# A change to a kernel

A Trainium2 kernel in raw Bass. Each change is traced through the code before it is run; then its result is given, and at the end why.

## The inputs

The reference program's inputs, by name, type and shape:

~~~text
L0_attn_x: float32 [1, 2048, 128]
L0_attn_Wq: float32 [128, 128]
L0_attn_bq: float32 [128]
L0_attn_Wk: float32 [128, 128]
L0_attn_bk: float32 [128]
L0_attn_Wv: float32 [128, 128]
L0_attn_bv: float32 [128]
L0_attn_Wo: float32 [128, 128]
L0_attn_bo: float32 [128]
L0_ffn_router_w: float32 [8, 128]
L0_ffn_expert_gate: float32 [8, 128, 256]
L0_ffn_expert_up: float32 [8, 128, 256]
L0_ffn_expert_down: float32 [8, 256, 128]
L0_ffn_shared_gate: float32 [128, 256]
L0_ffn_shared_up: float32 [128, 256]
L0_ffn_shared_down: float32 [256, 128]
~~~

## The kernel

This version passes the check below. Parts that the changes do not touch are left out, as marked.

~~~python
import struct
from contextlib import ExitStack
from itertools import combinations
import concourse.bass as bass
from concourse import mybir
F32 = mybir.dt.float32
BF16 = mybir.dt.bfloat16
F16 = mybir.dt.float16
I32 = mybir.dt.int32
ALU = mybir.AluOpType
ACT = mybir.ActivationFunctionType
AX = mybir.AxisListType
P = 128
BLK = 512
TPB = BLK // P
MASKED = -1.0e30
MINUS_ONES = struct.unpack('<f', bytes.fromhex('80bf80bf'))[0]
LN_EPS = 1e-5
PARTS = 3
LEAD = (12000, 11000, 8000, 8000)
PATIENCE = 0
HOLD = 15
EAGER = 6
LATENCY = 350
SPLIT_MAXIMA = 1600
PLACE_MAXIMA = 3000
JOB_COLUMNS = 60
SWITCH = 107
LAST_RATE = 1.3
PREPARE = ("x_in", "q_in", "k_in", "v_in")
START = (0, 2, 0, 6)
EXPERT_LOADS_AT = 5
SPREAD = (1, 1, 1, 2)
RING = 8
ROUTE_AT = 41
ORDER_AFTER = 4
EXPERTS_AT = 52
EARLY = 12
AHEAD = 4
GATHER_AHEAD = 4
FILL = (1, 3, 5, 3, 1)
SHARED_OUT_AT = 11
RETURN_AT = 11
MOMENTS_AT = 9
def make_plan(NB, G):
# ... lines 46 to 50 left out
    for B, g, t, c, hp in jobs:
        done.append(done[-1] + width(B, t, c) + JOB_COLUMNS)
    step_end, at = {}, 0
# ... lines 54 to 59 left out
    for B in range(NB):
# ... lines 61 to 83 left out
    clock = {"tensor": 0.0, "vector": 0.0, "scalar": 0.0}
    slots, ring, exp_done, max_ready, max_placed = [0.0, 0.0], [0.0] * 3, {}, {}, {}
    plan, job, turns, rows = [], 0, 0, P
    def switch(kind):
        nonlocal rows
        last, rows = rows, 64 if kind in ("scores", "probs") else 32 if kind == "values" else P
        return SWITCH if rows != last else 0
    def start_of(item):
        if item[0] == "scores":
            return max(clock["tensor"], slots[item[1] % 2])
        if item[0] == "values":
            return max(clock["tensor"], exp_done[item[2:]])
        if item[0] == "maxrows":
            return max(clock["tensor"], max_ready[item[1]], ring[turns % 3])
        if item[0] == "probs":
            s = G * item[2] + item[3]
            in_place = max_placed[s] if s in max_placed else max(max_ready[s], clock["tensor"]) + PLACE_MAXIMA
            return max(clock["tensor"], ring[turns % 3], ring[(turns + 1) % 3], in_place)
        if item[0] in costs:
            return max(clock["tensor"], ring[turns % 3])
        return clock["tensor"]
    def put(item):
        nonlocal job, turns
        kind = item[0]
        clock["tensor"] = start_of(item)
        if kind in costs or kind in ("scores", "probs", "values"):
            clock["tensor"] += switch(kind)
        plan.append(item)
        if kind == "scores":
            _, m, B, g, t, c, hp = item
            w = width(B, t, c)
            clock["tensor"] += 0.42 * w + 85 * (c == B)
            slots[m % 2] = clock["vector"] = max(clock["vector"], clock["tensor"] + LATENCY) + 2.08 * w + 64
            job += 1
            if job in step_end:
                put(("maxima", step_end[job]))
        elif kind == "maxima":
            clock["vector"] += 100
            max_ready[item[1]] = clock["vector"] + SPLIT_MAXIMA
        elif kind == "probs":
            w = BLK - P * max(0, item[4] - TPB * item[2])
            clock["tensor"] += 0.84 * w
            for _ in range(2):
                clock["scalar"] = max(clock["scalar"], clock["tensor"] + LATENCY) + 0.83 * w + 52
                ring[turns % 3] = clock["scalar"] + 60
                turns += 1
            exp_done[item[2:5]] = clock["scalar"] + LATENCY + (600 if item[4] >= TPB * item[2] else 0)
        elif kind == "values":
            clock["tensor"] += 1.67 * (BLK - P * max(0, item[4] - TPB * item[2]))
        elif kind in costs:
            tensor, reader, read, after = costs[kind]
            clock["tensor"] += tensor
            clock[reader] = max(clock[reader], clock["tensor"] + LATENCY) + read
            ring[turns % 3] = clock[reader] + 60
            clock[reader] += after
            turns += 1
            if kind in ("q_in", "k_in"):
                clock["scalar"] = max(clock["scalar"], clock["tensor"]) + 571
            if kind == "maxrows":
                max_placed[item[1]] = clock["tensor"] + PLACE_MAXIMA
                max_ready.pop(item[1])
        elif kind == "keep":
            clock["scalar"] += 478
        elif kind == "norm1":
            clock["vector"] += 260
# ... lines 149 to 173 left out
def block_kernel(nc, x, Wq, bq, Wk, bk, Wv, bv, Wo, bo, router_w, w_gate, w_up, w_down,
                 s_gate, s_up, s_down, out):
    _, T, D = x.shape
    H, HD = 16, 8
    G = H // 4
    NB, NT = T // BLK, T // P
    E, _, FF = w_gate.shape
    FC = FF // P
    NE = E + 1
    WAVES = ((0, NB - 1), (NB - 1, NB))
# ... lines 184 to 193 left out
    SCALE = float(HD) ** -0.5
    HALF = H // 2
    PRODUCTS = [(a, r) for a in reversed(range(PARTS)) for r in reversed(range(PARTS)) if a or r]
    HALVES = (slice(0, 64), slice(64, P))
    MAIN, REST = 0, 1
    VC = HD + 1
    assert D == P and H * HD == D and len(PRODUCTS) == HD and HD * HD == 64
    def head(g, i):
        return 2 * g + i // 2 + HALF * (i % 2)
    plan, tail = make_plan(NB, G)
    n_units = 2 * sum(1 for i in plan if i[0] == "probs")
    def experts(w):
        lo, hi = sorted_tiles[w]
        steps = []
        for k in range(lo - AHEAD - GATHER_AHEAD, hi + 1):
            step = [(kind, k + lag) for kind, lag in (("gather", AHEAD + GATHER_AHEAD), ("sorted_in", AHEAD), ("gate_up", AHEAD - 1),
                                                      ("hid_turn", 0), ("expert_out", -1)) if lo <= k + lag < hi]
            steps.append(step)
        return steps
# ... lines 213 to 227 left out
    filler = first_wave + [[it] for it in shared[:before_mine]]
    def fill(n):
        for _ in range(n):
            if filler:
                moe.extend(filler.pop(0))
# ... lines 233 to 265 left out
    for n, it in enumerate(plan):
# ... lines 267 to 277 left out
        elif it[0] == "shared":
            choices = [(0, 1), (2, 3)]
        else:
            continue
        mine = min(choices, key=lambda c: max(given.get(b, -1) for b in c))
        if it[0] == "probs":
            mine = sorted(mine, key=lambda b: given.get(b, -1))
            for i, b in enumerate(mine):
                unit = ("probs", 2 * it[1] + i)
                bank_of[unit] = b
                held_before[unit] = [holder[b]] if b in holder else []
                holder[b], given[b] = unit, n + i / 2
            continue
        bank_of[it] = mine[0]
        held_before[it] = sorted({holder[b] for b in mine if b in holder})
        for b in mine:
            holder[b], given[b] = it, n
    def upto(kind, item):
        return [it for it in plan if it[0] == kind].index(item) + 1
    ctx = ExitStack()
    with ctx:
        def sb(name, shape, dt):
            return ctx.enter_context(nc.sbuf_tensor(name, shape, dt))
        def sem(name):
            return ctx.enter_context(nc.semaphore(name))
        ident = sb("ident", [P, P], F32)
        ident_wide = sb("ident_wide", [P, 2 * P], BF16)
        mask_wide = sb("mask_wide", [P, P + 64], BF16)
        ident_bf = ident_wide[:, 64:64 + P]
        x_sb = sb("x_sb", [P, NT, D], F32)
        xT = sb("xT", [P, 2, BLK], F32)
        wT = sb("wT", [P, 4, D], F32)
        rT = sb("rT", [P, E], F32)
        bias_qk = sb("bias_qk", [P, 2], F32)
        bias_vo = sb("bias_vo", [P, 2, D], F32)
        qk_f = sb("qk_f", [P, 2, 2, BLK], F32)
        qk_parts = sb("qk_parts", [P, 2, 2, PARTS, BLK], BF16)
        q_stack = sb("q_stack", [P, 2, 2, HALF, BLK], BF16)
        k_stack = sb("k_stack", [P, NB, 2, HALF, BLK], BF16)
        v_aug = sb("v_aug", [P, NT, H * VC + 32 - VC], F32)
        probs = sb("probs", [P, RING, BLK], F32)
        part_max = sb("part_max", [P, 2, TPB, 4, NB], F32)
        row_max = sb("row_max", [P, 2, TPB, 4], F32)
        max_parts = sb("max_parts", [P, 2, TPB, 2, PARTS, 2], BF16)
        max_rows = sb("max_rows", [PARTS * 4, 2, BLK], BF16)
        oT = sb("oT", [P, 2, G, BLK], F32)
        w_nat = oT[:, 0, 0, :].rearrange("p (i d) -> p i d", i=4)
        r_nat = oT[0:E, 0, 1, 0:D]
        denom_inv = sb("denom_inv", [P, H], F32)
        o_norm = sb("o_norm", [P, 2, H, HD], F32)
        o_normT = sb("o_normT", [P, 2, P], F32)
        stats = sb("stats", [P, TPB, 6], F32)
        moments1 = sb("moments1", [P, TPB, 2], F32)
        rstd1 = sb("rstd1", [P, TPB], F32)
        minus_half = sb("minus_half", [P, NT - TPB], F32)
        w_gu = sb("w_gu", [P, NE, 2 * FF], F32)
        wd = sb("wd", [P, NE, FC, D], F32)
        x1T = [xT[:, 0, :], xT[:, 1, :], qk_f[:, 0, 0, :], qk_f[:, 0, 1, :]]
        xs = qk_f[:, 1, 0, :].rearrange("p (t d) -> p t d", t=TPB)
        logits = sb("logits", [P, TPB, E], F32)
        top = sb("top", [P, TPB], F32)
        best = sb("best", [P, TPB], F32)
        order = sb("order", [P, E], F32)
        score = sb("score", [P, TPB], F32)
        hot = sb("hot", [P, NT, E], BF16)
        hot_before = sb("hot_before", [P, NT + len(WAVES), E], BF16)
        after_q = q_stack[:, (NB - 1) % 2 ^ 1, :, :, :].rearrange("p m h t -> p (m h t)").bitcast(F32)
        after_parts = qk_parts[:, :, :, :, :].rearrange("p s b a t -> p (s b a t)").bitcast(F32)
        after_k = k_stack[:, :, :, :, :].rearrange("p b m h t -> p (b m h t)").bitcast(F32)
        def carve(region, shapes):
            at, made = 0, []
            for *shape, dt in shapes:
                n = 1
                for d in shape:
                    n *= d
                words = (n + 1) // 2 if dt in (F16, BF16) else n
                words += -words % 8
                view = region[:, at:at + words]
                view = view if dt == F32 else view.bitcast(dt)
                view = view[:, 0:n]
                names = "abc"[:len(shape)]
# ... lines 359 to 374 left out
        xs_dram = nc.dram_tensor("xs_dram", (T, D), F32, kind="Internal").ap()
        sorted_dram = [nc.dram_tensor(f"sorted_dram{w}", ((b - a) * P, D), F32, kind="Internal").ap()
                       for w, (a, b) in enumerate(sorted_tiles)]
        score_ps = ctx.enter_context(nc.psum_tensor("score_ps", [P, 2, 2, BLK], F32))
        ring_ps = ctx.enter_context(nc.psum_tensor("ring_ps", [P, 3, BLK], F32))
        out_ps = ctx.enter_context(nc.psum_tensor("out_ps", [P, BLK], F32))
        def bank(it, half=0):
            b = bank_of[it] + half
            if b < 4:
                return score_ps[:, b // 2, b % 2, :]
            return ring_ps[:, b - 4, :] if b < 7 else out_ps[:, :]
# ... lines 386 to 391 left out
        pool_step = sem("pool_step")
# ... lines 393 to 413 left out
        scores_read = sem("scores_read")
# ... lines 415 to 475 left out
        def of_wave(signals, k):
            w = wave_of(k)
            return signals[w], k - sorted_tiles[w][0]
# ... lines 479 to 481 left out
        STACKED = 16 * len(PRODUCTS)
        units_before = {B: sum(2 for it in plan if it[0] == "probs" and it[2] < B) for B in range(NB + 1)}
        def last_quad(s):
            B, g = divmod(s, G)
            return next(it[1:] for it in plan if it[0] == "values" and it[2:] == (B, g, TPB * (B + 1) - 1))
        @block.sync
        def _(sp):
            sp.dma_start(x_sb[:, 0:TPB, :], x_tiles[:, 0:TPB, :]).then_inc(x_loaded[0], 16)
            sp.dma_start(w_nat[:, 1, :], Wk).then_inc(qk_loaded, 16)
            for half in HALVES:
                sp.dma_start(bias_qk[half, 1:2], bk[half].rearrange("(h d) -> d h", d=HD),
                            allow_slow_non_contiguous=True).then_inc(bias_qk_loaded, 16)
            sp.dma_start(w_nat[:, 3, :], Wo).then_inc(vor_loaded, 16)
            sp.dma_start(r_nat, router_w).then_inc(vor_loaded, 16)
            for b in range(1, NB):
                sp.dma_start(x_sb[:, TPB * b:TPB * b + TPB, :],
                             x_tiles[:, TPB * b:TPB * b + TPB, :]).then_inc(x_loaded[b], 16)
            def stack(side, b, part):
                to = (q_stack, k_stack)[side]
                at = b % 2 if side == 0 else b
                parts = qk_parts[:, side, b % 2, part, :]
                if part == PARTS - 1:
                    sp.wait_ge(first_part_kept, 2 * b + side + 1)
                else:
                    sp.wait_ge((q_split, k_split)[side], (PARTS - 1) * b + PARTS - 1 - part)
                if side == 0 and b >= 2:
                    sp.wait_ge(exp_in_ready, units_before[b - 1])
                for p, product in enumerate(PRODUCTS):
                    if product[side] == part:
                        sp.dma_start(to[p:P:HD, at, MAIN, :, :], parts).then_inc((q_stacked, k_stacked)[side][b], 16)
                if part == 0:
                    sp.wait_ge((q_filled, k_filled)[side], (min(b, 1), b)[side] + 1)
                    sp.dma_start(to[0:P:HD, at, REST, :, :], parts).then_inc((q_lows_stacked, k_lows_stacked)[side][b], 16)
            def stack_block(b):
                for part in reversed(range(PARTS)):
                    for side in range(2):
                        stack(side, b, part)
            def load_expert(e):
                for half, (w, shared) in enumerate(((w_gate, s_gate), (w_up, s_up))):
                    sp.dma_start(w_gu[:, e, half * FF:(half + 1) * FF], w[e] if e < E else shared).then_inc(moe_loaded, 16)
                sp.dma_start(wd[:, e, :, :], (w_down[e] if e < E else s_down).rearrange("(c p) d -> p c d", p=P)
                             ).then_inc(moe_loaded, 16)
# ... lines 524 to 552 left out
                    sp.dma_start(out_tiles[:, TPB * b:TPB * b + TPB, :],
                                 y_out[:, TPB * b:TPB * b + TPB, :]).then_inc(y_stored, 16)
                elif it[0] == "last_norm":
                    T0 = it[1]
                    sp.wait_ge(last_y_ready, T0 - (NT - TPB) + 1)
                    sp.dma_start(out_tiles[:, T0, :], y_out[:, T0, :]).then_inc(y_stored, 16)
            sp.wait_ge(y_stored, 16 * (NB - 1 + TPB))
        @block.gpsimd
        def _(pool):
            chain = [0]
            def link(ins):
                chain[0] += 1
                ins.then_inc(maxima_step, 1)
                pool.wait_ge(maxima_step, chain[0])
            pool.memset(ident[:, :], 0.0).then_inc(pool_step, 1)
            pool.memset(mask_wide[:, :], 0.0).then_inc(pool_step, 1)
            pool.memset(ident_wide[:, :], 0.0).then_inc(pool_step, 1)
            pool.wait_ge(pool_step, 3)
            pool.affine_select(out=ident[:, :], in_=ident[:, :], compare_op=ALU.not_equal, fill=1.0,
                               base=0, pattern=[[-1, P]], channel_multiplier=1).then_inc(pool_step, 1)
            pool.wait_ge(pool_step, 4)
            pool.tensor_copy(ident_bf, ident[:, :]).then_inc(pool_step, 1)
            pool.affine_select(out=mask_wide[:, :], in_=mask_wide[:, :], compare_op=ALU.is_ge, fill=MASKED,
                               base=0, pattern=[[-1, P + 64]], channel_multiplier=1).then_inc(pool_step, 1)
            for i, bias in enumerate((bv, bo)):
                pool.dma_start(bias_vo[:, i, :], bias.rearrange("(a d) -> a d", a=1).to_broadcast([P, D])
                               ).then_inc(bias_vo_loaded, 16)
            pool.wait_ge(pool_step, 6)
            for b in range(NB):
                if b == 1:
                    pool.wait_ge(k_split, 2 * (PARTS - 1))
                    pool.memset(q_stack[:, 1, REST, :, :].bitcast(F32), 0.0).then_inc(q_filled, 1)
                    pool.wait_ge(q_filled, 2)
                pool.memset(k_stack[:, b, REST, :, :].bitcast(F32), MINUS_ONES).then_inc(k_filled, 1)
                pool.wait_ge(k_filled, b + 1)
                if b == 0:
                    pool.memset(v_aug[:, :, :], 1.0).then_inc(consts_ready, 1)
                    pool.wait_ge(consts_ready, 1)
            for e in range(E):
                pool.memset(order[:, e:e + 1], float(E - e)).then_inc(consts_ready, 1)
            for w, (a, b) in enumerate(tiles):
                pool.memset(hot_before[:, a + w, :], 0.0).then_inc(consts_ready, 1)
            steps = 6
            pool.memset(minus_half[:, :], -0.5).then_inc(pool_step, 1)
            steps += 1
            pool.wait_ge(pool_step, steps)
            pool.wait_ge(bias_vo_loaded, 32)
            for it in plan:
                kind = it[0]
                if kind == "v_in":
                    b = it[1]
                    pool.wait_ge(x_turned, b + 1)
                    here = x_sb[:, TPB * b:TPB * b + TPB, :]
                    pool.tensor_tensor(here, here, bias_vo[:, 1:2, :].to_broadcast([P, TPB, D]),
                                       ALU.add).then_inc(bo_added, 1)
                elif kind == "probs":
                    _, n, B, g, j, i = it
                    if i == 1 and j >= TPB * B:
                        pool.wait_ge(probs_ready, 2 * n + 2)
                        first = (2 * n - 2) % RING
                        square = probs[:, first:first + 4, 0:P]
                        pool.affine_select(out=square, in_=square, compare_op=ALU.is_ge, fill=0.0, base=0,
                                           pattern=[[0, 4], [1, P]], channel_multiplier=-1).then_inc(probs_masked, 1)
                elif kind == "maxima":
                    s = it[1]
# ... lines 618 to 634 left out
                elif kind == "mix_consts":
# ... lines 636 to 639 left out
                    pool.iota(column[:, :], [[1, P]], base=0, channel_multiplier=0,
                              allow_small_or_imprecise_dtypes=True).then_inc(mix_consts, 1)
                    pool.iota(tile_no[:, :], [[1, most_sorted]], base=0, channel_multiplier=0,
                              allow_small_or_imprecise_dtypes=True).then_inc(mix_consts, 1)
                    pool.iota(full_tiles[:, :], [[P, most_tiles]], base=0, channel_multiplier=0,
                              allow_small_or_imprecise_dtypes=True).then_inc(mix_consts, 1)
                    pool.iota(token[:, :], [[P, NT]], base=0, channel_multiplier=1,
                              allow_small_or_imprecise_dtypes=True).then_inc(mix_consts, 1)
                    pool.memset(lower[:, :, :], 1.0).then_inc(mix_consts, 1)
                    pool.memset(ones_bf[:, :], 1.0).then_inc(mix_consts, 1)
                    pool.wait_ge(mix_consts, 6)
                    pool.affine_select(out=earlier[:, :], in_=ones_bf[:, :], compare_op=ALU.is_ge, fill=0.0, base=-1,
                                       pattern=[[1, P]], channel_multiplier=-1).then_inc(mix_consts, 1)
                    pool.affine_select(out=lower[:, :, :], in_=lower[:, :, :], compare_op=ALU.is_ge, fill=0.0,
                                       base=-1, pattern=[[1, E], [-1, E]], channel_multiplier=0).then_inc(mix_consts, 1)
                elif kind == "route":
                    b = it[1]
# ... lines 657 to 660 left out
                    for t in range(TPB * b, TPB * b + TPB):
                        pool.tensor_tensor(hot_before[:, t + w + 1, :], hot_before[:, t + w, :], hot[:, t, :],
                                           ALU.add).then_inc(hot_summed, 1)
                        pool.wait_ge(hot_summed, t + 1)
                elif kind == "gather":
# ... lines 666 to 700 left out
        def _(act):
            act.dma_start(w_nat[:, 0, :], Wq).then_inc(qk_loaded, 16)
            for half in HALVES:
                act.dma_start(bias_qk[half, 0:1], bq[half].rearrange("(h d) -> d h", d=HD),
                             allow_slow_non_contiguous=True).then_inc(bias_qk_loaded, 16)
            act.dma_start(w_nat[:, 2, :], Wv).then_inc(vor_loaded, 16)
            act.wait_ge(w_turned, 1)
# ... lines 708 to 713 left out
            for it in plan:
# ... lines 715 to 719 left out
                elif kind in ("q_in", "k_in"):
                    b = it[1]
                    side = int(kind == "k_in")
                    act.wait_ge(qk_made, 2 * b + side + 1)
                    if b == 0:
                        act.wait_ge(bias_qk_loaded, 64)
                    if b >= 2:
                        act.wait_ge((q_stacked, k_stacked)[side][b - 2], STACKED)
                        act.wait_ge((q_lows_stacked, k_lows_stacked)[side][b - 2], 16)
                    act.activation(qk_parts[:, side, b % 2, PARTS - 1, :], bank(it), ACT.Identity,
                                   bias=bias_qk[:, side:side + 1]).then_inc(first_part_kept, 1)
                    if it == ("k_in", 0):
                        act.wait_ge(w_turned, 2)
                        act.activation(wT[:, 2:4, :], score_ps[:, 1, 0, 2 * D:4 * D].rearrange("p (i d) -> p i d", i=2),
                                       ACT.Copy).then_inc(w_kept, 1)
                        act.activation(rT[:, :], score_ps[:, 1, 1, 0:E], ACT.Copy).then_inc(w_kept, 1)
                elif kind == "probs":
                    _, n, B, g, j, i = it
                    w = BLK - P * max(0, j - TPB * B)
                    for u in (2 * n, 2 * n + 1):
# ... lines 740 to 742 left out
                        act.activation(probs[:, u % RING, 0:w], bank(("probs", u))[:, 0:w], ACT.Exp,
                                       scale=SCALE).then_inc(probs_ready, 1)
                elif kind == "maxrows":
                    s = it[1]
# ... lines 747 to 766 left out
                elif kind == "route":
                    b = it[1]
                    act.wait_ge(top_ready, b + 1)
                    act.activation(score[:, :], top[:, :], ACT.Tanh, scale=0.5).then_inc(score_tanh, 1)
                elif kind == "shared":
                    _, b, f = it
# ... lines 773 to 776 left out
                    act.activation(sig[:, r % 2, :], bank(it), ACT.Tanh,
                                   scale=0.5).then_inc(shared_tanh, 1)
                elif kind == "sorted_in" and wave_of(it[1]) == 1:
                    k = it[1]
# ... lines 781 to 783 left out
                elif kind == "expert_out" and wave_of(it[1]) == 1:
                    k = it[1]
                    act.wait_ge(expert_out_made, k + 1)
                    act.wait_ge(expert_out_stored[k % 4], 16 * (k // 4))
                    act.activation(x_out[:, k % 4, :], bank(it)[:, 0:D], ACT.Copy, scale=0.5).then_inc(expert_out_kept[1], 1)
                elif kind == "gate_up":
                    k = it[1]
# ... lines 791 to 793 left out
                    act.activation(x_hid[:, k % 4, :], bank(it)[:, 0:FF], ACT.Tanh,
                                   scale=0.5).then_inc(gate_tanh, 1)
                elif kind == "hid_turn":
                    k = it[1]
# ... lines 798 to 802 left out
        def _(dve):
            chain = [0]
            def link(ins):
                chain[0] += 1
                ins.then_inc(dve_step, 1)
                dve.wait_ge(dve_step, chain[0])
            def stats_of(first, n):
                for t in range(first, first + n):
                    last = dve.bn_stats(stats[:, t % TPB, :], x_sb[:, t, :])
                return last
            def moments_of(mean_var, var_eps, first, n):
                for t in range(n):
                    last = dve.bn_aggr(mean_var[:, t, :], stats[:, (first + t) % TPB, :])
                link(last)
                return dve.tensor_scalar(var_eps, mean_var[:, :, 1], LN_EPS, None, ALU.add)
            def normalised(mean_var, rstd, dst, src):
                return dve.tensor_scalar(dst, src, mean_var[:, 0:1], rstd, ALU.subtract, ALU.mult)
            dve.memset(q_stack[:, 0, REST, :, :].bitcast(F32), 0.0).then_inc(q_filled, 1)
            for it in plan:
                kind = it[0]
                if kind in ("q_in", "k_in"):
                    b = it[1]
                    side = int(kind == "k_in")
                    dve.wait_ge(first_part_kept, 2 * b + side + 1)
                    rest = qk_f[:, side, b % 2, :]
                    parts = qk_parts[:, side, b % 2, :, :]
                    dve.scalar_tensor_tensor(out=rest, in0=bank(it), scalar=bias_qk[:, side:side + 1], in1=parts[:, 2, :],
                                             op0=ALU.add, op1=ALU.subtract).then_inc(qk_kept, 1)
                    dve.wait_ge(qk_kept, 2 * b + side + 1)
                    split = (q_split, k_split)[side]
                    dve.tensor_copy(parts[:, 1, :], rest).then_inc(split, 1)
                    dve.wait_ge(split, (PARTS - 1) * b + 1)
                    link(dve.tensor_tensor(rest, rest, parts[:, 1, :], ALU.subtract))
                    dve.tensor_copy(parts[:, 0, :], rest).then_inc(split, 1)
                elif kind == "v_in":
                    b = it[1]
                    dve.wait_ge(v_made, b + 1)
                    if b == 0:
                        dve.wait_ge(bias_vo_loaded, 32)
                    dve.wait_ge(consts_ready, 1)
                    for t in range(TPB):
                        dst = v_aug[:, TPB * b + t, 0:H * VC].rearrange("p (h c) -> p h c", c=VC)[:, :, 0:HD]
                        last = dve.tensor_tensor(
                            dst, bank(it)[:, t * P:(t + 1) * P].rearrange("p (h c) -> p h c", c=HD),
                            bias_vo[:, 0, :].rearrange("p (h c) -> p h c", c=HD), ALU.add)
                    last.then_inc(v_kept, 1)
                elif kind == "scores":
                    _, m, B, g, t, c, hp = it
                    w = min(BLK, P * (TPB * B + t + 1) - BLK * c)
                    s = G * B + g
                    dve.wait_ge(scores_ready, m + 1)
                    dve.tensor_reduce(out=part_max[:, s % 2, t, 2 * hp:2 * hp + 2, c], in_=score_ps[:, m % 2, :, 0:w],
                                      axis=AX.X, op=ALU.max).then_inc(scores_read, 1)
                elif kind == "maxima":
                    s = it[1]
                    B = s // G
                    dve.wait_ge(scores_read, sum(2 * TPB * (q // G + 1) for q in range(s + 1)))
                    if s >= 2:
                        dve.wait_ge(max_ready, s - 1)
                    dve.tensor_reduce(out=row_max[:, s % 2, :, :], in_=part_max[:, s % 2, :, :, 0:B + 1],
                                      axis=AX.X, op=ALU.max).then_inc(max_made, 1)
                elif kind == "heads_turn":
                    T0 = it[1]
                    dve.wait_ge(heads_turned, T0 + 1)
                    by_head = bank(it).rearrange("p (h c) -> p h c", c=32)
                    link(dve.reciprocal(denom_inv[:, :], by_head[:, :, HD]))
                    if T0 >= 2:
                        dve.wait_ge(out_turned, T0 - 1)
# ... lines 871 to 873 left out
                elif kind == "out_proj":
                    T0 = it[1]
                    dve.wait_ge(out_projected, T0 + 1)
                    dve.wait_ge(bo_added, T0 // TPB + 1)
                    dve.tensor_tensor(x_sb[:, T0, :], bank(it)[:, 0:D], x_sb[:, T0, :], ALU.add).then_inc(y_made, 1)
                    dve.wait_ge(y_made, T0 + 1)
                    i = T0 % TPB
# ... lines 881 to 887 left out
                elif kind == "route":
# ... lines 889 to 893 left out
                    if b >= 1:
                        dve.wait_ge(xs_ready, b)
                    dve.tensor_reduce(out=top[:, :], in_=logits[:, :, :], axis=AX.X, op=ALU.max).then_inc(top_ready, 1)
                    dve.wait_ge(top_ready, b + 1)
                    spread = lambda v: v.rearrange("p (t a) -> p t a", a=1).to_broadcast([P, TPB, E])
# ... lines 899 to 923 left out
                elif kind == "shared_out":
# ... lines 925 to 927 left out
                    dve.scalar_tensor_tensor(out=so_far, in0=bank(it), scalar=0.5, in1=so_far,
                                             op0=ALU.mult, op1=ALU.add).then_inc(shared_added, 1)
                elif kind == "positions":
                    w = it[1]
# ... lines 932 to 935 left out
                    def over(v, n, inner):
                        m = v.shape[1]
                        if inner:
                            return v.rearrange("p (m a) -> p m a", a=1).to_broadcast([P, m, n])
                        return v.rearrange("p (a m) -> p a m", a=1).to_broadcast([P, n, m])
# ... lines 941 to 947 left out
                    link(dve.tensor_scalar(base, start, float(P), None, ALU.mult))
                    dve.tensor_tensor(slots[:, 0:n, :], pos, over(base, n, False), ALU.add).then_inc(positions_read, 1)
                    dve.wait_ge(positions_read, w + 1)
                    dve.tensor_tensor(before[:, 0:nx, :], over(tile_no[:, 0:nx], E, True), over(end, nx, False), ALU.is_ge)
# ... lines 952 to 1007 left out
                    last.then_inc(y_ready, 1)
                elif kind == "last_moments":
                    T0 = it[1]
                    dve.wait_ge(returned[T0], 16)
                    dve.wait_ge(shared_added, NB)
                    link(dve.tensor_tensor(x_sb[:, T0, :], x_sb[:, T0, :], yg[:, T0, :], ALU.add))
                    link(stats_of(T0, 1))
                    moments_of(moments2[:, T0:T0 + 1, :], rstd2[:, T0:T0 + 1], T0, 1).then_inc(last_var_ready, 1)
                elif kind == "last_norm":
                    T0 = it[1]
                    dve.wait_ge(last_rstd_ready, T0 - (NT - TPB) + 1)
                    normalised(moments2[:, T0, :], rstd2[:, T0:T0 + 1], y_out[:, T0, :], x_sb[:, T0, :]).then_inc(last_y_ready, 1)
        @block.tensor
        def _(pe):
            mm, turn = pe.matmul, pe.transpose
            pe.wait_ge(pool_step, 6)
            pe.wait_ge(qk_loaded, 32)
            for i in range(2):
                last = turn(score_ps[:, 1, 0, i * P:(i + 1) * P], w_nat[:, i, :], ident[:, :])
            last.then_inc(w_turned, 1)
            def wait_bank(it):
                for last in held_before[it]:
                    read = {"probs": probs_ready, "x_in": x_kept, "q_in": qk_kept, "k_in": qk_kept, "v_in": v_kept,
                            "maxrows": max_rows_kept, "heads_turn": heads_normed, "out_turn": out_turn_kept,
                            "out_proj": y_made, "x_turn": x1T_kept, "route": logits_read,
                            "shared_out": shared_added, "positions": positions_read, "order": order_ready,
                            "sorted_in": sorted_kept, "hid_turn": hid_kept, "expert_out": expert_out_kept,
                            "scores": scores_read, "gate_up": expert_hid_ready, "shared": shared_ready}[last[0]]
                    count = {"shared": FC * last[1] + last[-1], "q_in": 2 * last[1], "k_in": 2 * last[1] + 1}.get(last[0], last[1])
                    if last[0] in ("sorted_in", "expert_out"):
                        read, count = of_wave(read, count)
                    pe.wait_ge(read, count + 1)
            expert = {}
            def load_expert(k):
                expert[k] = pe.value_load(expert_i[0:1, k:k + 1], min_val=0, max_val=E - 1)
            for it in plan:
# ... lines 1044 to 1052 left out
                elif kind in ("q_in", "k_in"):
# ... lines 1054 to 1056 left out
                    if b == 0:
                        pe.wait_ge(w_kept, side + 1)
                    pe.wait_ge(x_kept, b + 1)
                    mm(bank(it), wT[:, side, :], xT[:, b % 2, :], start=True, stop=True).then_inc(qk_made, 1)
                    if it == ("k_in", 0):
                        pe.wait_ge(vor_loaded, 48)
                        for i in range(2, 4):
                            turn(score_ps[:, 1, 0, i * P:(i + 1) * P], w_nat[:, i, :], ident[:, :])
                        turn(score_ps[:, 1, 1, 0:E], r_nat, ident[0:E, 0:E]).then_inc(w_turned, 1)
                elif kind == "v_in":
                    b = it[1]
# ... lines 1068 to 1071 left out
                    for t in range(TPB):
                        last = mm(bank(it)[:, t * P:(t + 1) * P], xT[:, b % 2, t * P:(t + 1) * P], wT[:, 2, :],
                                  start=True, stop=True)
                    last.then_inc(v_made, 1)
                elif kind == "scores":
                    _, m, B, g, t, c, hp = it
                    T0 = TPB * B + t
                    w = min(BLK, P * (T0 + 1) - BLK * c)
                    if m >= 2:
                        pe.wait_ge(scores_read, m - 1)
                    elif m == 0:
                        pe.wait_ge(v_kept, 1)
                    elif m == 1:
                        pe.wait_ge(w_kept, 4)
                    if g == 0 and t == 0:
                        pe.wait_ge(k_stacked[c], STACKED)
                        pe.wait_ge(q_stacked[B], STACKED)
                    for x, half in enumerate(HALVES):
                        hh = 2 * g + hp
                        last = mm(score_ps[:, m % 2, x, 0:w], q_stack[half, B % 2, MAIN, hh, t * P:(t + 1) * P],
                                  k_stack[half, c, MAIN, hh, 0:w], start=True, stop=c < B)
                    if c == B:
                        for y, skip in enumerate((0, 64)):
                            for x, half in enumerate(HALVES):
                                at = 64 * (x - y)
                                last = mm(score_ps[:, m % 2, x, w - P + skip:w], ident_wide[half, 64 + at:64 + at + P],
                                          mask_wide[half, at + skip:at + P], start=False, stop=y == 1)
                    last.then_inc(scores_ready, 1)
                elif kind == "maxrows":
                    s = it[1]
                    wait_bank(it)
                    pe.wait_ge(max_ready, s + 1)
                    for t in range(TPB):
                        last = mm(bank(it)[0:4 * PARTS, t * P:(t + 1) * P],
                                  max_parts[:, s % 2, t, :, :, :].rearrange("p x a j -> p (x a j)"), ident_bf,
                                  start=True, stop=True)
                    last.then_inc(max_turned, 1)
                elif kind == "probs":
                    _, n, B, g, j, i = it
                    s = G * B + g
                    skip = P * max(0, j - TPB * B)
                    w = BLK - skip
                    hh = 2 * g + i
                    if j == 0 and i == 0:
                        pe.wait_ge(max_rows_placed[s % 2], 32 * (s // 2 + 1))
                        if g == 0:
                            pe.wait_ge(q_lows_stacked[B], 16)
                            pe.wait_ge(k_lows_stacked[B], 16)
                    keys = slice(j % TPB * P, (j % TPB + 1) * P)
                    for rows in (MAIN, REST):
                        for x, half in enumerate(HALVES):
                            unit = ("probs", 2 * n + x)
                            if rows == MAIN:
                                wait_bank(unit)
                            last = mm(bank(unit)[:, 0:w], k_stack[half, j // TPB, rows, hh, keys],
                                      q_stack[half, B % 2, rows, hh, skip:BLK], start=rows == MAIN, stop=rows == REST)
                            if rows == REST:
                                last.then_inc(exp_in_ready, 1)
# ... lines 1130 to 1157 left out
                elif kind == "out_turn":
                    wait_bank(it)
                    pe.wait_ge(heads_normed, it[1] + 1)
                    turn(bank(it)[:, 0:P], o_norm[:, it[1] % 2, :, :].rearrange("p h c -> p (h c)"), ident[:, :]).then_inc(out_turned, 1)
                elif kind == "out_proj":
                    wait_bank(it)
                    pe.wait_ge(out_turn_kept, it[1] + 1)
                    mm(bank(it)[:, 0:D], o_normT[:, it[1] % 2, :], wT[:, 3, :], start=True, stop=True).then_inc(out_projected, 1)
                elif kind == "x_turn":
                    b = it[1]
# ... lines 1168 to 1198 left out
                elif kind == "positions":
# ... lines 1200 to 1208 left out
                    mm(bank(it)[:, n * E:n * E + E], ones_bf[:, :], hot_before[:, hi + w, :],
                       start=True, stop=True).then_inc(positions_made, 1)
                elif kind == "order":
                    w = it[1]
# ... lines 1213 to 1220 left out
                elif kind == "sorted_in":
                    k = it[1]
                    wait_bank(it)
                    pe.wait_ge(gathered[k % 8], 16 * (k // 8 + 1))
                    turn(bank(it)[:, 0:P], xg[:, k % 8, :], ident[:, :]).then_inc(sorted_turned, 1)
                elif kind == "gate_up":
                    k = it[1]
# ... lines 1228 to 1233 left out
                    mm(bank(it), xgT[:, k % 4, :], w_gu[:, bass.ds(e, 1), :].rearrange("p a n -> p (a n)"),
                       start=True, stop=True).then_inc(gate_up_made, 1)
                    if k + 1 < sorted_tiles[wave_of(k)][1]:
                        load_expert(k + 1)
# ... lines 1238 to 1253 left out
_INS = ['L0_attn_x', 'L0_attn_Wq', 'L0_attn_bq', 'L0_attn_Wk', 'L0_attn_bk', 'L0_attn_Wv', 'L0_attn_bv',
        'L0_attn_Wo', 'L0_attn_bo', 'L0_ffn_router_w', 'L0_ffn_expert_gate', 'L0_ffn_expert_up',
        'L0_ffn_expert_down', 'L0_ffn_shared_gate', 'L0_ffn_shared_up', 'L0_ffn_shared_down']
_OUTS = [((1, 2048, 128), 'float32')]
def kernel(**inputs):
# ... lines 1259 to 1264 left out
    for name in _INS:
        a = _np.ascontiguousarray(inputs[name])
        arrays[f"in_{name}_dram"] = a
        args.append(nc.dram_tensor(f"in_{name}_dram", a.shape, _mybir.dt.from_np(a.dtype), kind="ExternalInput").ap())
    for i, (shape, dtype) in enumerate(_OUTS):
        dt = _mybir.dt.from_np(_np.dtype(dtype))
        args.append(nc.dram_tensor(f"out_{i}_dram", shape, dt, kind="ExternalOutput").ap())
# ... lines 1272 to 1276 left out
~~~

## The check

Each version is built for the chip and then run in the instruction-level simulator with its race detector on. The run must end, and the outputs must be finite and agree with the reference within bounds. A version can fail by a data race, a semaphore race, a deadlock, NaN or inf, wrong values, a read of memory that it has not written, or a refusal by the build. The simulator fills memory that was never written with NaN and refuses most reads of bytes that still belong to an earlier tile.

## Change 1, to the kernel above

~~~diff
--- before.py
+++ after.py
@@ -14,6 +14,7 @@
 BLK = 512
 TPB = BLK // P
 MASKED = -1.0e30
+LOWEST = -3.0e38
 MINUS_ONES = struct.unpack('<f', bytes.fromhex('80bf80bf'))[0]
 LN_EPS = 1e-5
 PARTS = 3
@@ -112,8 +113,8 @@
         if kind == "scores":
             _, m, B, g, t, c, hp = item
             w = width(B, t, c)
-            clock["tensor"] += 0.42 * w + 85 * (c == B)
-            slots[m % 2] = clock["vector"] = max(clock["vector"], clock["tensor"] + LATENCY) + 2.08 * w + 64
+            clock["tensor"] += 0.42 * w
+            slots[m % 2] = clock["vector"] = max(clock["vector"], clock["tensor"] + LATENCY) + 2.08 * w + 64 + 120 * (c == B)
             job += 1
             if job in step_end:
                 put(("maxima", step_end[job]))
@@ -301,9 +302,7 @@
         def sem(name):
             return ctx.enter_context(nc.semaphore(name))
         ident = sb("ident", [P, P], F32)
-        ident_wide = sb("ident_wide", [P, 2 * P], BF16)
-        mask_wide = sb("mask_wide", [P, P + 64], BF16)
-        ident_bf = ident_wide[:, 64:64 + P]
+        ident_bf = sb("ident_bf", [P, P], BF16)
         x_sb = sb("x_sb", [P, NT, D], F32)
         xT = sb("xT", [P, 2, BLK], F32)
         wT = sb("wT", [P, 4, D], F32)
@@ -332,6 +331,7 @@
         minus_half = sb("minus_half", [P, NT - TPB], F32)
         w_gu = sb("w_gu", [P, NE, 2 * FF], F32)
         wd = sb("wd", [P, NE, FC, D], F32)
+        mask = qk_f[:, 1, 1, 0:BLK // 2].bitcast(BF16)
         x1T = [xT[:, 0, :], xT[:, 1, :], qk_f[:, 0, 0, :], qk_f[:, 0, 1, :]]
         xs = qk_f[:, 1, 0, :].rearrange("p (t d) -> p t d", t=TPB)
         logits = sb("logits", [P, TPB, E], F32)
@@ -565,19 +565,19 @@
                 ins.then_inc(maxima_step, 1)
                 pool.wait_ge(maxima_step, chain[0])
             pool.memset(ident[:, :], 0.0).then_inc(pool_step, 1)
-            pool.memset(mask_wide[:, :], 0.0).then_inc(pool_step, 1)
-            pool.memset(ident_wide[:, :], 0.0).then_inc(pool_step, 1)
-            pool.wait_ge(pool_step, 3)
+            pool.memset(mask, 0.0).then_inc(pool_step, 1)
+            pool.wait_ge(pool_step, 2)
             pool.affine_select(out=ident[:, :], in_=ident[:, :], compare_op=ALU.not_equal, fill=1.0,
                                base=0, pattern=[[-1, P]], channel_multiplier=1).then_inc(pool_step, 1)
-            pool.wait_ge(pool_step, 4)
-            pool.tensor_copy(ident_bf, ident[:, :]).then_inc(pool_step, 1)
-            pool.affine_select(out=mask_wide[:, :], in_=mask_wide[:, :], compare_op=ALU.is_ge, fill=MASKED,
-                               base=0, pattern=[[-1, P + 64]], channel_multiplier=1).then_inc(pool_step, 1)
+            pool.wait_ge(pool_step, 3)
+            pool.tensor_copy(ident_bf[:, :], ident[:, :]).then_inc(pool_step, 1)
+            square = mask[:, BLK - P:BLK]
+            pool.affine_select(out=square, in_=square, compare_op=ALU.is_ge, fill=MASKED,
+                               base=0, pattern=[[-1, P]], channel_multiplier=1).then_inc(pool_step, 1)
             for i, bias in enumerate((bv, bo)):
                 pool.dma_start(bias_vo[:, i, :], bias.rearrange("(a d) -> a d", a=1).to_broadcast([P, D])
                                ).then_inc(bias_vo_loaded, 16)
-            pool.wait_ge(pool_step, 6)
+            pool.wait_ge(pool_step, 5)
             for b in range(NB):
                 if b == 1:
                     pool.wait_ge(k_split, 2 * (PARTS - 1))
@@ -592,7 +592,7 @@
                 pool.memset(order[:, e:e + 1], float(E - e)).then_inc(consts_ready, 1)
             for w, (a, b) in enumerate(tiles):
                 pool.memset(hot_before[:, a + w, :], 0.0).then_inc(consts_ready, 1)
-            steps = 6
+            steps = 5
             pool.memset(minus_half[:, :], -0.5).then_inc(pool_step, 1)
             steps += 1
             pool.wait_ge(pool_step, steps)
@@ -824,7 +824,7 @@
                     b = it[1]
                     side = int(kind == "k_in")
                     dve.wait_ge(first_part_kept, 2 * b + side + 1)
-                    rest = qk_f[:, side, b % 2, :]
+                    rest = qk_f[:, side, 0, :]
                     parts = qk_parts[:, side, b % 2, :, :]
                     dve.scalar_tensor_tensor(out=rest, in0=bank(it), scalar=bias_qk[:, side:side + 1], in1=parts[:, 2, :],
                                              op0=ALU.add, op1=ALU.subtract).then_inc(qk_kept, 1)
@@ -851,8 +851,17 @@
                     w = min(BLK, P * (TPB * B + t + 1) - BLK * c)
                     s = G * B + g
                     dve.wait_ge(scores_ready, m + 1)
-                    dve.tensor_reduce(out=part_max[:, s % 2, t, 2 * hp:2 * hp + 2, c], in_=score_ps[:, m % 2, :, 0:w],
-                                      axis=AX.X, op=ALU.max).then_inc(scores_read, 1)
+                    if c < B:
+                        dve.tensor_reduce(out=part_max[:, s % 2, t, 2 * hp:2 * hp + 2, c], in_=score_ps[:, m % 2, :, 0:w],
+                                          axis=AX.X, op=ALU.max).then_inc(scores_read, 1)
+                    else:
+                        if m == 0:
+                            dve.wait_ge(pool_step, 5)
+                        for x in range(2):
+                            last = dve.tensor_tensor_reduce(
+                                out=score_ps[:, m % 2, x, 0:w], in0=score_ps[:, m % 2, x, 0:w], in1=mask[:, BLK - w:BLK], scale=1.0,
+                                scalar=LOWEST, op0=ALU.add, op1=ALU.max, accum_out=part_max[:, s % 2, t, 2 * hp + x, c:c + 1])
+                        last.then_inc(scores_read, 1)
                 elif kind == "maxima":
                     s = it[1]
                     B = s // G
@@ -1020,7 +1029,7 @@
         @block.tensor
         def _(pe):
             mm, turn = pe.matmul, pe.transpose
-            pe.wait_ge(pool_step, 6)
+            pe.wait_ge(pool_step, 5)
             pe.wait_ge(qk_loaded, 32)
             for i in range(2):
                 last = turn(score_ps[:, 1, 0, i * P:(i + 1) * P], w_nat[:, i, :], ident[:, :])
@@ -1089,13 +1098,7 @@
                     for x, half in enumerate(HALVES):
                         hh = 2 * g + hp
                         last = mm(score_ps[:, m % 2, x, 0:w], q_stack[half, B % 2, MAIN, hh, t * P:(t + 1) * P],
-                                  k_stack[half, c, MAIN, hh, 0:w], start=True, stop=c < B)
-                    if c == B:
-                        for y, skip in enumerate((0, 64)):
-                            for x, half in enumerate(HALVES):
-                                at = 64 * (x - y)
-                                last = mm(score_ps[:, m % 2, x, w - P + skip:w], ident_wide[half, 64 + at:64 + at + P],
-                                          mask_wide[half, at + skip:at + P], start=False, stop=y == 1)
+                                  k_stack[half, c, MAIN, hh, 0:w], start=True, stop=True)
                     last.then_inc(scores_ready, 1)
                 elif kind == "maxrows":
                     s = it[1]
@@ -1103,7 +1106,7 @@
                     pe.wait_ge(max_ready, s + 1)
                     for t in range(TPB):
                         last = mm(bank(it)[0:4 * PARTS, t * P:(t + 1) * P],
-                                  max_parts[:, s % 2, t, :, :, :].rearrange("p x a j -> p (x a j)"), ident_bf,
+                                  max_parts[:, s % 2, t, :, :, :].rearrange("p x a j -> p (x a j)"), ident_bf[:, :],
                                   start=True, stop=True)
                     last.then_inc(max_turned, 1)
                 elif kind == "probs":
~~~

### Trace

1. Hunks in order.
 - New constant `LOWEST`, -3.0e38.
 - `make_plan`: the scores cost moves from the tensor clock to the vector clock for `c == B`, so the plan order may shift.
 - `ident_wide` and `mask_wide` go; `ident_bf` becomes its own [P, P] BF16 tensor.
 - `mask` is a bf16 view of `qk_f[:, 1, 1, 0:256]`, 512 columns.
 - GpSimd set-up: five `pool_step` increments in place of six, and `steps = 5`.
 - `rest` becomes `qk_f[:, side, 0, :]` for every block.
 - Vector scores: the diagonal case becomes two `tensor_tensor_reduce` calls, in place in `score_ps`, with a `pool_step` wait at `m == 0`.
 - Tensor engine: first wait is 5; the masking matmuls go and `stop=True`; `maxrows` reads `ident_bf[:, :]`.

2. `pool_step` counting. The memsets of `ident` and `mask` give 1 and 2, and `pool.wait_ge(pool_step, 2)` needs both. The select into `ident` gives 3, and that is waited for. The copy into `ident_bf` and the select into `square` give 4 and 5, and `pool.wait_ge(pool_step, 5)` needs both. `minus_half` then gives 6, with `steps` equal to 6 when `pool.wait_ge(pool_step, steps)` runs. The sixth increment is issued after the wait for 5, so no waiter for 5 can be satisfied by it in place of an earlier one. The select over `square` reads zeros that the wait for 2 has already ordered. All printed waits agree. Some lines are left out, and an unseen wait for 7 cannot be judged.

3. Mask geometry. For `c == B`, `w = min(512, 128*(4B+t+1) - 512B) = 128*(t+1)`: 128, 256, 384, 512 for t = 0..3. `mask[:, BLK - w:BLK]` is columns 384:512, 256:512, 128:512, 0:512, always w wide and always ending in the square. The square keeps 0 where p - col >= 0 and takes `MASKED` elsewhere. Partition p is the query in tile t and the last 128 score columns are keys of that tile, so a key above the query gets -1e30. The earlier columns add zero. This is the causal mask that the removed matmuls added.

4. Is the new instruction legal? in0 and out are fp32 in PSUM, in1 is bf16 in SBUF, and `accum_out` is fp32 in SBUF of shape [P, 1]. The Trainium skill's PSUM page allows a vector instruction at most one tensor input from PSUM; there is exactly one. The write into PSUM is a 4-byte dtype, which that page asks for. In0 and out are the same pattern, so the overlap is exact, and a PSUM operand excludes the two-port modes that would split it. All operands start at partition 0. The Trainium skill does not spell out this builder name's arguments; `scale=1.0`, add, then max seeded by `LOWEST` gives the masked row maximum, and -1e30 lies above -3e38, so the seed never wins. The diagonal key is always present.

5. Coverage of `part_max`. The old reduce wrote entries `2*hp` and `2*hp + 1` at column c; the loop over x writes `2*hp + 0` and `2*hp + 1` at `c:c + 1`. For block 0, c = 0 only; for block 3, c = 0..2 take the old path and c = 3 the new one. Still one `scores_read` per job, so the sums in `maxima` (8 jobs per step for B = 0, 32 for B = 3) hold.

6. Only `last`, the x = 1 instruction, increments `scores_read`. Can the tensor engine then overwrite bank x = 0 too early? The vector queue is strict FIFO, and step x = 1 starts after x = 0's pipe has drained. Job m waits `scores_read >= m - 1`, which counts job m-2, the same slot; its x = 1 completion follows its x = 0 completion. The `maxima` reduce reads `part_max` only after `dve.wait_ge(scores_read, ...)`, so the same-engine read-after-write is covered by a semaphore, accumulator outputs included. Between the two x instructions nothing written is shared: different banks, different `part_max` words.

7. In the other direction, `last.then_inc(scores_ready, 1)` now sits on the x = 1 scores matmul. The two halves are different row tiles and write different banks, x = 0 and x = 1. The Trainium skill's TensorE page states that matmuls complete in program order, so one increment on the last covers both, and the in-place vector write cannot meet a live matmul on its bank. With `start=True` on the next use, leftover vector-written values are overwritten.

8. First read of the mask. `if m == 0: dve.wait_ge(pool_step, 5)` lies inside the `else`. Does job 0 reach it? Block 0 has only c = 0 = B, and the first job in the printed use (`elif m == 0: pe.wait_ge(v_kept, 1)`) is block 0's. The order of `jobs` is in left-out lines, but block 0's are likely first. Later jobs run behind that wait on the same engine.

9. Who else writes `qk_f[:, 1, 1, :]`? Formerly `rest` did for the key side of blocks 1 and 3. With slot 0 fixed that ends. `x1T` takes `qk_f[:, 0, 0]` and `qk_f[:, 0, 1]`; `xs` takes `qk_f[:, 1, 0]`. The carve lines are partly left out; the printed regions are `q_stack`, `qk_parts` and `k_stack`. The mask bytes stay untouched through block 3's last scores, as far as printed.

10. Sharing slot 0: does block b+1's `scalar_tensor_tensor` overwrite `rest` while block b's copy into `parts[:, 0, :]` still reads? Both are vector instructions. For side 0 of block 1, the vector queue has meanwhile run `k_in` of block 0 with `dve.wait_ge(qk_kept, 2)`, on an instruction behind that copy; FIFO puts the copy before it. For side 1, `q_in` of block 1 waits `qk_kept >= 3` likewise. Blocks 2 and 3 repeat this with 5, 6 and 7. No DMA or scalar instruction printed reads `rest`; the stacking DMAs read `qk_parts`, still double-buffered and guarded by the `q_stacked[b - 2]` waits.

11. Slot 0 against its later owners. `x1T[2]` is `qk_f[:, 0, 0]`, formerly last used by block 2's queries, now by block 3's. Block 3's inputs are needed before block 3's scores, and block 2's `x_turn` follows its attention, projection and `y_made`. `xs` on `qk_f[:, 1, 0]` now follows `k_in` of block 3 rather than of block 2. If the first route came ahead of `k_in` 3, its outgoing DMA could meet the rewrite. `make_plan` is partly left out. `x1T[1]` is `xT[:, 1, :]`, which block 3's projections still read, and the first wave covers blocks 0 to 2, which suggests routing inside block 3's attention. Nothing printed shows a collision; this stays the residual risk.

12. Remaining names. No printed line uses `ident_wide` or `mask_wide` any more. `ident_bf` is written under that name by the GpSimd copy before `pool_step` 5, which the tensor engine awaits at its start. Space shrinks. Changed costs only reorder the plan, whose holders and waits are derived from it; a bank's readers still come from `held_before`.

13. Weighing. The arithmetic of mask and maximum agrees, the counts close, and the in-place PSUM write is ordered by `scores_ready` and `scores_read`. The riskiest new access is the mask in `qk_f[:, 1, 1]`, closed by `rest = qk_f[:, side, 0, :]` together with the wait on `pool_step`; second is `xs` against block 3's `rest`, resting on plan order not fully printed. The forecast is that the version passes, with a data race on slot 0 as the likeliest alternative.

Verdict before the run: it passes the check (chance of passing: 77 in 100).

### Result

The version passed the check. It also gave the right result on a Trainium2 chip.

## Why change 1 passed

A near version failed with a data race:

~~~text
RaceCondition: Single-core race (core 0)
WRITE(qk_f) without proper synchronization with prior op WRITE(qk_f) which is DVE instruction #26, but this WRITE is only synchronized with DVE instructions through #20.
Prior Instruction I-3392 : DVE TENSOR_TENSOR_REDUCE_ADD_MAX wait:S[pool_step]>=5 out=[dt.bfloat16@qk_f_set+3584:[[4096, 128], [1, 128]], dt.float32@part_max_set:[[128, 128], [1, 1]]] in=[dt.float32@score_ps_set:[[2048, 128], [1, 128]], dt.bfloat16@qk_f_set+3456:[[4096, 128], [1, 128]], -300000000000000000000000000000000000000, 1] isa_opcode=174 verify=True op_name=TENSOR_TENSOR_REDUCE_ADD_MAX rd1_en=True subdim=0 shape=CustomDveShape.TTSS imm2=0.0 row=1 perf_max=0 stateful=False 
[cut]
~~~

From that version to this one:

~~~diff
--- before.py
+++ after.py
@@ -333,5 +333,4 @@
         wd = sb("wd", [P, NE, FC, D], F32)
         mask = qk_f[:, 1, 1, 0:BLK // 2].bitcast(BF16)
-        masked = qk_f[:, 1, 1, BLK // 2:BLK].bitcast(BF16)
         x1T = [xT[:, 0, :], xT[:, 1, :], qk_f[:, 0, 0, :], qk_f[:, 0, 1, :]]
         xs = qk_f[:, 1, 0, :].rearrange("p (t d) -> p t d", t=TPB)
@@ -861,5 +860,5 @@
                         for x in range(2):
                             last = dve.tensor_tensor_reduce(
-                                out=masked[:, 0:w], in0=score_ps[:, m % 2, x, 0:w], in1=mask[:, BLK - w:BLK], scale=1.0,
+                                out=score_ps[:, m % 2, x, 0:w], in0=score_ps[:, m % 2, x, 0:w], in1=mask[:, BLK - w:BLK], scale=1.0,
                                 scalar=LOWEST, op0=ALU.add, op1=ALU.max, accum_out=part_max[:, s % 2, t, 2 * hp + x, c:c + 1])
                         last.then_inc(scores_read, 1)
~~~

The weakest place is the elementwise output that each `tensor_tensor_reduce` must write somewhere. Two calls run back to back for `x in range(2)`, with no wait between them. Here the output goes to `score_ps[:, m % 2, x, 0:w]`, so the two calls write different banks, and the accumulators go to different words through `2 * hp + x`. A slot is rewritten only after the tensor engine's `pe.wait_ge(scores_read, m - 1)` and the vector engine's wait on `scores_ready`.

The near version sent both outputs to `masked[:, 0:w]`. `masked` starts at bf16 element 3 * 1024 + 512 = 3584 of `qk_f`, the message's output offset; the message's `in1` at 3456 is `mask[:, 384:512]`. The width 128, `part_max` offset 0 and `pool_step` >= 5 make I-3392 the `m == 0`, `x = 0` call, DVE instruction #26. The later write had waited only through #20. It is likely the `x = 1` call; the message is cut there.

The deciding rule comes from the message: for the race detector, two writes of the same bytes by the vector engine need a wait or an explicit drain between them, program order not being enough. Nothing printed reads `masked`, so harm on a chip from that version is doubtful, and no chip run of it is shown.

The trace in hindsight. The forecast was right. Step 6 decided it: the two calls share neither a bank nor a `part_max` word.

Step 6 is false in "starts after x = 0's pipe has drained". The Trainium skill's VectorE page says a next op that is not held starts earlier, and calls the drain no visibility fence. Disjoint outputs, the vector queue's order and the semaphores carry the case.

Step 10 is false in "repeat this with 5, 6 and 7": the waits for blocks 2 and 3 are 4, 5, 6 and 7, the 4 coming from `k_in` of block 1.

Step 8 guessed at the job order; the message's wait and offsets support it for the near version. Step 11 rested on left-out plan lines, steps 2 and 9 partly; the pass settles their doubts for the simulator.

To carry over. When a fused vector reduce replaces a plain one, check where its unwanted elementwise output lands: consecutive calls with no wait or explicit drain between them need disjoint outputs, since the race detector does not take program order on the vector engine as synchronization.
